# A change to a kernel

A Trainium2 kernel in raw Bass. Each change is traced through the code before it is run; then its result is given, and at the end why.

## The inputs

The reference program's inputs, by name, type and shape:

~~~text
L0_attn_x: float32 [16, 256, 256]
L0_attn_W_in: float32 [9248, 256]
L0_attn_conv_w: float32 [512, 1, 4]
L0_attn_conv_b: float32 [512]
L0_attn_A_log: float32 [32]
L0_attn_D_param: float32 [512]
L0_attn_dt_bias: float32 [32]
L0_attn_W_out: float32 [256, 512]
L0_ffn_gate_w: float32 [8, 256]
L0_ffn_w_up: float32 [704, 256]
L0_ffn_w_gate: float32 [704, 256]
L0_ffn_w_down: float32 [256, 704]
L0_ffn_up_A: float32 [8, 16, 256]
L0_ffn_up_B: float32 [8, 704, 16]
L0_ffn_gate_A: float32 [8, 16, 256]
L0_ffn_gate_B: float32 [8, 704, 16]
L0_ffn_down_A: float32 [8, 16, 704]
L0_ffn_down_B: float32 [8, 256, 16]
~~~

## The kernel

This version passes the check below. Parts that the changes do not touch are left out, as marked.

~~~python
import math
from contextlib import ExitStack
import concourse.bass as bass
from concourse import mybir
F32 = mybir.dt.float32
F32R = mybir.dt.float32r
ACT = mybir.ActivationFunctionType
ALU = mybir.AluOpType
AX_X = mybir.AxisListType.X
P = 128
SEQS, SEQ, DM = 16, 256, 256
TOK = SEQS * SEQ
TILES = TOK // P
KT = DM // P
H, HD, N = 32, 16, 128
DI = H * HD
CT = DI // P
TAPS = 4
GH = 4
GROUPS = H // GH
GCH = GH * HD
CPS = SEQ // P
BLK = 512
NBLK = TOK // BLK
TPB = BLK // P
E, R = 8, 16
# ... lines 27 to 32 left out
def f32(ap):
    return ap.bitcast(F32)
class Scope:
    over = []
    def __init__(self, nc, ctx, stage):
        self.nc, self.ctx, self.stage = nc, ctx, stage
    def sb(self, name, shape, dt=F32):
        return self.ctx.enter_context(self.nc.sbuf_tensor(f"{self.stage}_{name}", shape, dt))
    def bank(self, name):
        return self.ctx.enter_context(self.nc.psum_tensor(f"{self.stage}_{name}", [P, 512], F32))
    def sem(self, name):
        made = self.nc.alloc_semaphore(f"{self.stage}_{name}")
        self.over.append(made)
        return made
# ... lines 47 to 50 left out
def at_least(eng, sem, value):
    if not isinstance(value, int) or value > 0:
        eng.wait_ge(sem, value)
def finish_moments(v, st, mean, rstd, stats_done, step, var_ready, root_done, rstd_done):
    v.wait_ge(stats_done, TILES)
    v.tensor_tensor(mean[:], st[:, :, 1], st[:, :, 4], ALU.add).then_inc(step, 1)
    v.tensor_tensor(rstd[:], st[:, :, 1], st[:, :, 4], ALU.subtract).then_inc(step, 1)
# ... lines 58 to 64 left out
    v.tensor_scalar(rstd[:], rstd[:], EPS, None, ALU.add).then_inc(var_ready, 1)
    v.wait_ge(root_done, 1)
    v.reciprocal(rstd[:], rstd[:]).then_inc(rstd_done, 1)
    v.wait_ge(rstd_done, 1)
def stage_load_and_moments(nc, d, keep):
    with ExitStack() as ctx:
# ... lines 71 to 76 stand in the diff
        block = ctx.enter_context(nc.Block())
        @block.sync
# ... lines 79 to 85 stand in the diff
                v.wait_ge(x_in[c], 16)
                for t in range(4 * c, 4 * c + 4):
                    v.bn_stats(st[:, t, :], x_sb[:, t, :]).then_inc(stats_done, 1)
# ... lines 89 to 102 stand in the diff
        ident = sc.sb("ident", [P, P])
        xn = [sc.sb(f"xn{k}", [P, CPS, DM]) for k in range(2)]
        vbuf = [sc.sb(f"vbuf{k}", [P, CT, TAPS - 1 + SEQ]) for k in range(2)]
        acc = [sc.sb(f"acc{k}", [P, CT, SEQ]) for k in range(2)]
        vs = [sc.sb(f"vs{k}", [P, CT, SEQ]) for k in range(2)]
        vtok = [sc.sb(f"vtok{k}", [P, CPS, DI]) for k in range(2)]
        ps_t = [sc.bank(f"ps_t{k}") for k in range(2)]
# ... lines 110 to 117 stand in the diff
            sc.sem(n) for n in ("v_done", "v_evac", "dt_done", "dt_evac", "conv_step", "silu_done"))
        vt_done, vtok_c0, vtok_c1 = (sc.sem(n) for n in ("vt_done", "vtok_c0", "vtok_c1"))
        vT_out = [sc.sem(f"vT_out{k}") for k in range(2)]
        vtok_out = [sc.sem(f"vtok_out{k}") for k in range(2)]
        PC = CT - 1
# ... lines 123 to 125 left out
        pconv_step = sc.sem("pconv_step")
        block = ctx.enter_context(nc.Block())
# ... lines 128 to 133 left out
            for s in range(SEQS - 2, SEQS + 3):
                slot(s, s % 2)
        def live(n):
            return not isinstance(n, int) or 0 <= n < SEQS
        def starts(s):
# ... lines 139 to 147 stand in the diff
                m = s - 2
                if live(m):
                    sp.wait_ge(silu_done, m + 1)
                    sp.dma_start(vT_view[:, :, bass.ds(m * SEQ, SEQ)], vs[k][:]).then_inc(vT_out[k], 16)
                if live(m - 1):
                    sp.wait_ge(vtok_c0, m)
                    sp.wait_ge(vtok_c1, m)
                    sp.dma_start(d["val"][bass.ds(m - 1, 1)].rearrange("s p c q -> p (s c) q"), vtok[1 - k][:]
                                 ).then_inc(vtok_out[1 - k], 16)
            slots(sp, slot)
            keep["stores"] = [(vT_out[k], 16 * (SEQS // 2)) for k in range(2)] + [
# ... lines 159 to 165 stand in the diff
            def slot(s, k):
                n, j = s - 1, 1 - k
                if live(n):
                    for tap in range(TAPS - 1):
                        if tap == 0:
                            pool.wait_ge(v_evac, 2 * n + 2)
                        at_least(pool, pconv_step, PSTEPS * n + 2 * tap)
                        pool.tensor_tensor(tapped[:], vbuf[j][:, PC, tap:tap + SEQ],
                                           taps[:, PC, tap:tap + 1].broadcast_to([P, SEQ]), ALU.mult
                                           ).then_inc(pconv_step, 1)
                        pool.wait_ge(pconv_step, PSTEPS * n + 2 * tap + 1)
                        pool.tensor_tensor(acc[j][:, PC, :], acc[j][:, PC, :], tapped[:], ALU.add
                                           ).then_inc(pconv_step, 1)
            slots(pool, slot)
        @block.tensor
        def _(pe):
            pe.wait_ge(small_in, 64)
            def slot(s, k):
                n, o = s - 1, s - 3
                if starts(s):
                    at_least(pe, xlo_done, s - 1)
                    pe.wait_ge(xn_ready, s + 1)
                    for kt in range(KT):
                        for c in range(CPS):
                            last = pe.transpose(ps_t[k][:, kt * SEQ + c * P:kt * SEQ + (c + 1) * P],
# ... lines 191 to 198 stand in the diff
                        at_least(pe, v_evac, 2 * n + b - 1)
                        for ct in (2 * b, 2 * b + 1):
                            out = ps_v[b][:, (ct % 2) * SEQ:(ct % 2 + 1) * SEQ]
                            ch = slice(ct * P, (ct + 1) * P)
                            for kt in range(KT):
                                last = three_passes(pe, out, w_h[:, kt, ch], w_l[:, kt, ch],
                                                    xh[:, kt, cols], xl[:, kt, cols],
                                                    kt == 0, kt == KT - 1)
                        last.then_inc(v_done, 1)
                    at_least(pe, dt_evac, n)
                    for kt in range(KT):
                        last = three_passes(pe, ps_dt[:, 0:SEQ], w_h[:, kt, DI:], w_l[:, kt, DI:],
                                            xh[:, kt, cols], xl[:, kt, cols], kt == 0, kt == KT - 1)
                    last.then_inc(dt_done, 1)
                if live(o):
                    pe.wait_ge(silu_done, o + 1)
                    for c, evac in ((0, vtok_c0), (1, vtok_c1)):
                        at_least(pe, evac, o)
                        for ct in range(CT):
                            last = pe.transpose(ps_o[c][:, ct * P:(ct + 1) * P],
                                                vs[1 - k][:, ct, c * P:(c + 1) * P], ident[:])
                        last.then_inc(vt_done, 1)
# ... lines 221 to 229 stand in the diff
                if starts(s):
                    act.wait_ge(tr_done, s + 1)
                    act.activation(xh[:, :, bass.ds(s * SEQ, SEQ)],
                                   ps_t[k][:].rearrange("p (a b) -> p a b", a=KT), ACT.Copy
                                   ).then_inc(xhi_done, 1)
                if live(n):
# ... lines 236 to 239 left out
                    for b in range(2):
                        act.wait_ge(v_done, 2 * n + b + 1)
                        act.activation(vbuf[j][:, 2 * b:2 * b + 2, TAPS - 1:],
                                       ps_v[b][:].rearrange("p (a b) -> p a b", a=2), ACT.Copy)
                        for ct in (2 * b, 2 * b + 1):
                            last = act.activation(acc[j][:, ct, :], ps_v[b][:, (ct % 2) * SEQ:(ct % 2 + 1) * SEQ],
                                                  ACT.Identity, bias=conv_b[:, ct:ct + 1],
                                                  scale=taps[:, ct, TAPS - 1:TAPS])
                        last.then_inc(v_evac, 1)
                    act.wait_ge(dt_done, n + 1)
                    rows = slice(H * j, H * (j + 1))
                    act.activation(dt_raw[rows, bass.ds((n - j) * (SEQ // 2), SEQ)], ps_dt[rows, 0:SEQ],
                                   ACT.Identity, bias=dt_bias[rows, 0:1]).then_inc(dt_evac, 1)
                if live(m):
# ... lines 254 to 257 left out
                    act.activation(vs[k][:], acc[k][:], ACT.Silu).then_inc(silu_done, 1)
                if live(m - 1):
                    o, kk = m - 1, 1 - k
                    act.wait_ge(vt_done, 2 * o + 1)
                    at_least(act, vtok_out[kk], 8 * (o - kk))
                    act.activation(vtok[kk][:, 0, :], ps_o[0][:], ACT.Copy).then_inc(vtok_c0, 1)
# ... lines 264 to 272 stand in the diff
                    t = s * CPS + c
                    last = v.tensor_scalar(xn[k][:, c, :], x_sb[:, bass.ds(t, 1), :], mean[:, bass.ds(t, 1)],
                                           rstd[:, bass.ds(t, 1)], ALU.subtract, ALU.mult)
                last.then_inc(xn_ready, 1)
            def slot(s, k):
                n = s - 1
                if starts(s):
                    v.wait_ge(xhi_done, s + 1)
                    cols = bass.ds(s * SEQ, SEQ)
                    v.tensor_tensor(xl[:, :, cols], ps_t[k][:].rearrange("p (a b) -> p a b", a=KT),
                                    f32(xh[:, :, cols]), ALU.subtract).then_inc(xlo_done, 1)
                if starts(s + 1):
                    normalise(s + 1, 1 - k)
                if live(n):
                    j = 1 - k
                    v.wait_ge(v_evac, 2 * n + 2)
                    for tap in range(TAPS - 1):
                        for ct in range(PC):
                            if tap:
                                v.wait_ge(conv_step, STEPS * n + PC * (tap - 1) + ct + 1)
                            v.scalar_tensor_tensor(acc[j][:, ct, :], vbuf[j][:, ct, tap:tap + SEQ],
                                                   taps[:, ct, tap:tap + 1], acc[j][:, ct, :],
                                                   ALU.mult, ALU.add).then_inc(conv_step, 1)
                if live(s - 3):
                    o, kk = s - 3, 1 - k
                    v.wait_ge(vt_done, 2 * o + 2)
# ... lines 299 to 304 stand in the diff
        sc = Scope(nc, ctx, "dec")
        dt, cumT = keep["dt"], keep["cumT"]
        az, ex, cum, carry = (sc.sb(n, [2 * H, TOK // 2]) for n in ("az", "ex", "cum", "carry"))
        a_log, na, ident = sc.sb("a_log", [2 * H, 1]), sc.sb("na", [2 * H, 1]), sc.sb("ident", [2 * H, 2 * H])
        ps = [sc.bank(f"ps{b}") for b in range(2)]
        small_in, ones, carry_ready, a_exp, na_done = (
            sc.sem(n) for n in ("small_in", "ones", "carry_ready", "a_exp", "na_done"))
        az_done, ex_done, ln_done, sp_done, ld_done, cum_done, tr_done, cumT_done, cum_out = (
            sc.sem(n) for n in ("az_done", "ex_done", "ln_done", "sp_done", "ld_done", "cum_done",
                                "tr_done", "cumT_done", "cum_out"))
        CH = 4
        W = TOK // 2 // CH
        HALF = TOK // 4 // P
        part = [slice(c * W, (c + 1) * W) for c in range(CH)]
        block = ctx.enter_context(nc.Block())
        @block.sync
        def _(sp):
            sp.dma_start(a_log[:], d["a_log"]).then_inc(small_in, 16)
            sp.dma_start(ident[:], d["ident"][0:2 * H, 0:2 * H]).then_inc(small_in, 16)
            by_parity = d["cum"].rearrange("h (s two l) -> two h s l", two=2, l=SEQ)
            pairs = W // SEQ
            for c in range(CH):
                sp.wait_ge(cum_done, c + 1)
                for odd in range(2):
                    sp.dma_start(by_parity[odd][:, c * pairs:(c + 1) * pairs, :],
                                 cum[odd * H:(odd + 1) * H, part[c]].rearrange("h (s l) -> h s l", l=SEQ)
                                 ).then_inc(cum_out, 16)
            for stored, value in keep["stores"]:
                sp.wait_ge(stored, value)
            sp.wait_ge(cum_out, 32 * CH)
        @block.gpsimd
        def _(pool):
            pool.memset(carry[:], 1.0).then_inc(ones, 1)
            pool.wait_ge(ones, 1)
            pool.memset(carry[:].rearrange("h (s l) -> h s l", l=SEQ)[:, :, 0:1], 0.0).then_inc(carry_ready, 1)
        @block.scalar
        def _(act):
            for c in range(CH):
                act.wait_ge(az_done, c + 1)
                act.activation(ex[:, part[c]], az[:, part[c]], ACT.Exp).then_inc(ex_done, 1)
            act.wait_ge(small_in, 32)
            act.activation(na[:], a_log[:], ACT.Exp).then_inc(a_exp, 1)
            for c in range(CH):
                act.wait_ge(ex_done, c + 1)
                act.activation(ex[:, part[c]], ex[:, part[c]], ACT.Ln, bias=1.0).then_inc(ln_done, 1)
            act.wait_ge(na_done, 1)
            for c in range(CH):
                act.wait_ge(sp_done, c + 1)
                act.activation(dt[:, part[c]], dt[:, part[c]], ACT.Copy, scale=na[:, 0:1]).then_inc(ld_done, 1)
# ... lines 354 to 378 left out
        def _(pe):
            pe.wait_ge(small_in, 32)
            for b in range(2):
                for t in range(HALF):
                    col = (b * HALF + t) * P
                    if col % W == 0:
                        pe.wait_ge(cum_done, col // W + 1)
                    last = pe.transpose(ps[b][:, t * 2 * H:(t + 1) * 2 * H], cum[:, col:col + P], ident[:])
                last.then_inc(tr_done, 1)
def stage_mixer(nc, d, keep):
    with ExitStack() as ctx:
        sc = Scope(nc, ctx, "mix")
        xh, xl, cumT = (keep[n] for n in ("xh", "xl", "cumT"))
        mask = sc.sb("mask", [P, P])
        weights = Weights(sc, "gate", [("w", keep["wg_h"], keep["wg_l"],
                                        [((slice(None), slice(None), slice(None)), d["w_gate"])])])
        w_raw = [sc.sb(f"w_raw{j}", [P, KT, 2 * N]) for j in range(GH)]
        w_h = [sc.sb(f"w_h{j}", [P, KT, 2 * N], F32R) for j in range(GH)]
        w_l = [sc.sb(f"w_l{j}", [P, KT, 2 * N], F32R) for j in range(GH)]
# ... lines 398 to 400 left out
        d_param = sc.sb("d_param", [GCH, GROUPS])
# ... lines 402 to 415 left out
        small_in, zeroed = sc.sem("small_in"), sc.sem("zeroed")
        vT_in = [sc.sem(f"vT_in{k}") for k in range(2)]
        dv_done, ylo_done, yhi_done = sc.sem("dv_done"), sc.sem("ylo_done"), sc.sem("yhi_done")
        w_in = [sc.sem(f"w_in{j}") for j in range(GH)]
        cum_in = [sc.sem(f"cum_in{k}") for k in range(2)]
        v_in = [sc.sem(f"v_in{k}") for k in range(2)]
        y_out = [sc.sem(f"y_out{k}") for k in range(2)]
        w_hi, w_lo = sc.sem("w_hi"), sc.sem("w_lo")
        dif_done, msk_done, vh_done, vp_done = (
            sc.sem(n) for n in ("dif_done", "msk_done", "vh_done", "vp_done"))
        p_done, bh_done, bl_done, c_done, exp_done = (
            sc.sem(n) for n in ("p_done", "bh_done", "bl_done", "c_done", "exp_done"))
        mt_done, mh_done, ml_done, pv_done, y_evac = (
            sc.sem(n) for n in ("mt_done", "mh_done", "ml_done", "pv_done", "y_evac"))
        ITERS = GROUPS * SEQS
        UNITS = GH * ITERS
        block = ctx.enter_context(nc.Block())
# ... lines 433 to 455 left out
                        iteration(g * SEQS + s, g, s, k)
                end_of_group(g)
            for i in range(ITERS, ITERS + 4):
                iteration(i, GROUPS - 1, i, i % 2)
        def live(n, end):
# ... lines 461 to 468 stand in the diff
                    sp.dma_start(w_raw[j][:], d["w_bc"][bass.ds((g % GROUPS) * GH + j, 1)].rearrange("h p k n -> p (h k) n")
                                 ).then_inc(w_in[j], 16)
            def iteration(i, g, s, k):
                if live(i, ITERS):
                    at_least(sp, msk_done, i - 1)
# ... lines 474 to 476 left out
                    sp.dma_start(vst[k][:], d["val"][bass.ds(s, 1), :, :, bass.ds(g * GCH, GCH)]
# ... lines 478 to 482 left out
                    sp.wait_ge(y_evac, i - 2)
                    sp.dma_start(d["y"][bass.ds(i - 3, 1)].rearrange("i c l -> (i c) l"), yst[1 - k][:]
                                 ).then_inc(y_out[1 - k], 16)
            def next_weights(g):
                load_weights(g + 1)
# ... lines 488 to 493 stand in the diff
            for j in range(GH):
                sp.wait_ge(w_in[j], 16 * (GROUPS + 1))
        @block.gpsimd
        def _(pool):
            for k in range(2):
                pool.memset(f32(vp[k][:]), 0.0).then_inc(zeroed, 1)
            weights.zero(pool)
            pool.wait_ge(zeroed, 2)
            pool.wait_ge(small_in, 32)
            def diag(k, part):
                return bass.AP(vp[k], part * GCH, [[CPS * GH * P, P], [GH * P, CPS], [P + HD, GH], [1, HD]])
            def iteration(i, g, s, k):
                if live(i, ITERS):
                    pool.wait_ge(cum_in[k], 8 * (i - k) + 16)
                    at_least(pool, mt_done, GH * (i - 1))
                    for c in range(CPS):
                        row = cumT[:, bass.ds(s * CPS + c, 1), bass.ds(g * GH, GH)].rearrange("p o h -> p (o h)")
                        w = SEQ if c == 0 else P
                        pool.tensor_tensor(dec[k][:, :, c * SEQ:c * SEQ + w], cum[k][:, :, c * P:c * P + w],
                                           row.unsqueeze(2).broadcast_to([P, GH, w]), ALU.subtract
# ... lines 514 to 518 left out
                    pool.tensor_tensor(tri, tri, mask[:].unsqueeze(1).unsqueeze(1).broadcast_to([P, GH, 2, P]),
# ... lines 520 to 523 left out
                    pool.tensor_tensor(diag(k, 1), v4, diag(k, 0).bitcast(F32), ALU.subtract
                                       ).then_inc(vp_done, 1)
            walk(pool, iteration)
        @block.tensor
        def _(pe):
            pe.wait_ge(zeroed, 2)
            def iteration(i, g, s, k):
                cols = None
                for j in range(GH):
                    t = i * GH + j
                    if live(i, ITERS):
                        pe.wait_ge(w_lo, g * GH + j + 1)
                        at_least(pe, bl_done, t - 3)
                        cols = bass.ds(s * SEQ, SEQ)
                        for b in range(2):
                            for kt in range(KT):
# ... lines 540 to 572 left out
        def _(act):
            act.wait_ge(small_in, 32)
            def split_weights(g, j):
                act.wait_ge(w_in[j], g * 16 + 16)
                act.activation(w_h[j][:], w_raw[j][:], ACT.Copy).then_inc(w_hi, 1)
            def last(i, g, s, k):
                iteration(i, g, s, k, True)
            def iteration(i, g, s, k, last=False):
                if live(i - 2, ITERS):
                    act.wait_ge(pv_done, GH * (i - 1))
                    at_least(act, y_evac, i - 2)
                    act.activation(y_lo[:], ps_y[k][GCH:, 0:SEQ], ACT.Copy).then_inc(ylo_done, 1)
                for j in range(GH):
                    t = i * GH + j
                    if live(t - 3, UNITS):
# ... lines 588 to 590 left out
                        act.activation(m_h[r][:], m_f[(j + 1) % 2][:], ACT.Copy).then_inc(mh_done, 1)
                    if live(i, ITERS):
# ... lines 593 to 597 left out
                        act.activation(bc_h[j % 2][:], ps_p[j][:], ACT.Copy).then_inc(bh_done, 1)
# ... lines 599 to 612 left out
        def _(v):
            def split_weights(g, j):
                v.wait_ge(w_hi, g * GH + j + 1)
                v.tensor_tensor(w_l[j][:], w_raw[j][:], f32(w_h[j][:]), ALU.subtract).then_inc(w_lo, 1)
# ... lines 617 to 654 left out
class Weights:
    def __init__(self, sc, name, items):
        self.items = items
        self.raws = [sc.sb(f"{name}_{label}", list(hi.shape)) for label, hi, _, _ in items]
        self.loaded = [sc.sem(f"{name}_{label}_loaded") for label, _, _, _ in items]
        self.zeroed, self.hi_done, self.lo_done = (
            sc.sem(f"{name}_{n}") for n in ("zeroed", "hi_done", "lo_done"))
    def zero(self, pool):
        for raw in self.raws:
            pool.memset(raw[:], 0.0).then_inc(self.zeroed, 1)
    def load(self, sp):
        for i, (_, _, _, loads) in enumerate(self.items):
            sp.wait_ge(self.zeroed, i + 1)
            for where, src in loads:
                sp.dma_start(self.raws[i][where], src).then_inc(self.loaded[i], 16)
    def split_hi(self, act, first=0, end=None):
        for i, (_, hi, _, loads) in list(enumerate(self.items))[first:end]:
            act.wait_ge(self.loaded[i], 16 * len(loads))
            act.activation(hi[:], self.raws[i][:], ACT.Copy).then_inc(self.hi_done, 1)
    def split_lo(self, eng):
        for i, (_, hi, lo, _) in enumerate(self.items):
            eng.wait_ge(self.hi_done, i + 1)
            eng.tensor_tensor(lo[:], self.raws[i][:], f32(hi[:]), ALU.subtract).then_inc(self.lo_done, 1)
def stage_mixer_out(nc, d, keep):
    with ExitStack() as ctx:
        sc = Scope(nc, ctx, "out")
# ... lines 681 to 684 left out
        weights = Weights(sc, "w", [("out", wo_h, wo_l, [(every, d["w_out"])])])
# ... lines 686 to 692 left out
        y_in = [sc.sem(f"y_in{k}") for k in range(2)]
        g_done, sg_done, u_done, uh_done, ul_done = (
            sc.sem(n) for n in ("g_done", "sg_done", "u_done", "uh_done", "ul_done"))
        o_done, x_done, stats_done, step, var_ready, root_done, rstd_done, x_out = (
            sc.sem(n) for n in ("o_done", "x_done", "stats_done", "step", "var_ready", "root_done",
                                "rstd_done", "x_out"))
        block = ctx.enter_context(nc.Block())
# ... lines 700 to 710 left out
        def _(sp):
            weights.load(sp)
            y_view = d["y"].rearrange("(c f s) r l -> f r c s l", c=CT, f=2)
            def slot(n, k):
                if live(n):
                    at_least(sp, ul_done, CT * (n - 1))
                    for half in range(2):
                        rows = slice(half * GCH, (half + 1) * GCH)
                        for ct in range(CT):
                            sp.dma_start(yb[k][rows, ct, :].rearrange("p (s l) -> p s l", l=SEQ),
                                         y_view[half, :, ct, bass.ds(n * 2, 2), :]).then_inc(y_in[k], 16)
                if live(n - 2):
                    sp.wait_ge(x_done, 2 * (n - 1))
                    sp.dma_start(d["x1"][:, bass.ds((n - 2) * TPB, TPB), :],
                                 x_sb[:, bass.ds((n - 2) * TPB, TPB), :]).then_inc(x_out, 16)
            slots(sp, slot)
            sp.wait_ge(x_out, 16 * NBLK)
        @block.tensor
        def _(pe):
            def slot(n, k):
# ... lines 731 to 740 left out
                if live(m):
                    if isinstance(n, int) and n == 1:
                        pe.wait_ge(weights.lo_done, 1)
                    pe.wait_ge(ul_done, CT * n)
# ... lines 745 to 755 left out
        def _(act):
            weights.split_hi(act)
            def slot(n, k):
                if live(n):
                    for ct in range(CT):
                        act.wait_ge(g_done, CT * n + ct + 1)
                        at_least(act, u_done, CT * (n - 1) + ct + 1)
                        act.activation(sg[ct][:], ps_g[ct][:], ACT.Silu).then_inc(sg_done, 1)
                    for ct in range(CT):
                        act.wait_ge(u_done, CT * n + ct + 1)
                        at_least(act, o_done, 2 * (n - 1))
                        act.activation(u_h[k][:, ct, :], yb[k][:, ct, :], ACT.Copy).then_inc(uh_done, 1)
            slots(act, slot)
            act.wait_ge(var_ready, 1)
            act.activation(rstd[:], rstd[:], ACT.Sqrt).then_inc(root_done, 1)
        @block.gpsimd
        def _(pool):
            weights.zero(pool)
            def slot(n, k):
                if live(n):
                    pool.wait_ge(y_in[k], 64 * (n - k) + 128)
                    for ct in range(CT):
                        pool.wait_ge(sg_done, CT * n + ct + 1)
                        pool.tensor_tensor(yb[k][:, ct, :], yb[k][:, ct, :], sg[ct][:], ALU.mult
                                           ).then_inc(u_done, 1)
            slots(pool, slot)
        @block.vector
        def _(v):
            weights.split_lo(v)
            def slot(n, k):
                m = n - 1
                if live(n):
                    for ct in range(CT):
                        v.wait_ge(uh_done, CT * n + ct + 1)
                        v.tensor_tensor(u_l[k][:, ct, :], yb[k][:, ct, :], f32(u_h[k][:, ct, :]), ALU.subtract
                                        ).then_inc(ul_done, 1)
                if live(m):
                    for b in range(2):
                        v.wait_ge(o_done, 2 * m + b + 1)
                        two = bass.ds(m * TPB + 2 * b, 2)
                        v.tensor_tensor(x_sb[:, two, :], ps_o[b][:].rearrange("p (q d) -> p q d", q=2),
                                        x_sb[:, two, :], ALU.add).then_inc(x_done, 1)
                    for q in range(TPB):
                        v.wait_ge(x_done, 2 * m + q // 2 + 1)
                        one = bass.ds(m * TPB + q, 1)
                        v.bn_stats(st[:, one, :].rearrange("p o s -> p (o s)"),
                                   x_sb[:, one, :].rearrange("p o d -> p (o d)")).then_inc(stats_done, 1)
            slots(v, slot)
            finish_moments(v, st, mean, rstd, stats_done, step, var_ready, root_done, rstd_done)
def stage_route(nc, d, keep, expert_weights):
    with ExitStack() as ctx:
        sc = Scope(nc, ctx, "rt")
        x_sb, mean, rstd = keep["x"], keep["mean"], keep["rstd"]
        wr_h, wr_l = (sc.sb(n, [P, KT, P], F32R) for n in ("wr_h", "wr_l"))
        weights = Weights(sc, "w", [("route", wr_h, wr_l, [((slice(None), slice(None), slice(0, E)), d["w_route"])])]
                          + expert_weights)
        ident = sc.sb("ident", [P, P])
# ... lines 813 to 829 left out
        small_in = sc.sem("small_in")
        xn_ready, tr_done, hi_done, lo_done, l_done, lT_done, lt_done, lg_done = (
            sc.sem(n) for n in ("xn_ready", "tr_done", "hi_done", "lo_done", "l_done", "lT_done",
                                "lt_done", "lg_done"))
        x2_out = [sc.sem(f"x2_out{k}") for k in range(2)]
        step, top_done, topT_done, mx_done, soft_exp, soft_done, hotT_done, hot_copied, out = (
            sc.sem(n) for n in ("step", "top_done", "topT_done", "mx_done", "soft_exp", "soft_done",
                                "hotT_done", "hot_copied", "out"))
        block = ctx.enter_context(nc.Block())
# ... lines 839 to 855 left out
        def _(sp):
            sp.dma_start(ident[:], d["ident"]).then_inc(small_in, 16)
            sp.dma_start(rank[:], d["rank"]).then_inc(small_in, 16)
            weights.load(sp)
            def slot(n, k):
                if live(n):
                    sp.wait_ge(hi_done, n + 1)
                    sp.dma_start(d["x2h"][bass.ds(n, 1)].rearrange("n p k l -> p (n k) l"), f32(x2h[k][:])
                                 ).then_inc(x2_out[k], 16)
                    sp.wait_ge(lo_done, n + 1)
                    sp.dma_start(d["x2l"][bass.ds(n, 1)].rearrange("n p k l -> p (n k) l"), f32(x2l[k][:])
                                 ).then_inc(x2_out[k], 16)
            slots(sp, slot)
            sp.wait_ge(hot_copied, 1)
            for b in range(4):
                sp.dma_start(d["hot"][:, b * 8 * P:(b + 1) * 8 * P].rearrange("q (t l) -> t q l", t=8),
                             hotT[:, b, :]).then_inc(out, 16)
            sp.wait_ge(soft_done, 1)
            sp.dma_start(d["soft"].rearrange("r (s l) -> (r s) l", l=SEQ), soft[:]).then_inc(out, 16)
            sp.wait_ge(out, 5 * 16)
            for k in range(2):
                sp.wait_ge(x2_out[k], 32 * (NBLK // 2))
        @block.tensor
        def _(pe):
            pe.wait_ge(small_in, 32)
            def slot(n, k):
# ... lines 882 to 890 left out
                if live(m):
                    if isinstance(n, int) and n == 1:
                        pe.wait_ge(weights.lo_done, 1)
# ... lines 894 to 917 left out
        def _(pool):
            weights.zero(pool)
            weights.split_lo(pool)
        @block.scalar
        def _(act):
            weights.split_hi(act, 0, 1)
            def slot(n, k):
                m = n - 1
                if live(n):
                    act.wait_ge(tr_done, n + 1)
                    at_least(act, x2_out[k], 16 * (n - k))
                    at_least(act, l_done, n - 1)
                    for kt in range(KT):
                        last = act.activation(x2h[k][:, kt, :], ps_t[k][kt][:], ACT.Copy)
                    last.then_inc(hi_done, 1)
                if live(m):
                    act.wait_ge(l_done, m + 1)
                    at_least(act, lt_done, m - 1)
                    act.activation(lgT[1 - k][:], ps_l[:], ACT.Copy).then_inc(lT_done, 1)
            slots(act, slot, lambda first, end: weights.split_hi(act, first, end))
            act.wait_ge(mx_done, 1)
            act.activation(soft[:], ps_top[0:2 * SEQS, 0:SEQ], ACT.Exp, bias=mx[:, 0:1],
                           accum_out=tot[:, 0:1]).then_inc(soft_exp, 1)
            act.wait_ge(hotT_done, 1)
            act.activation(hotT[:].rearrange("p b l -> p (b l)"), ps_hot[:], ACT.Copy).then_inc(hot_copied, 1)
        @block.vector
        def _(v):
            v.wait_ge(small_in, 32)
# ... lines 946 to 970 left out
            for r in range(2):
# ... lines 972 to 974 left out
                v.tensor_copy(top[:, :, r, :].rearrange("p c s -> p s c"),
                              best[:].rearrange("p (s c) -> p s c", c=CPS)).then_inc(top_done, 1)
# ... lines 977 to 1006 left out
def expert_weights(xh, xl, d):
# ... lines 1008 to 1016 left out
    al = slice(None)
# ... lines 1018 to 1031 left out
def stage_experts(nc, d, w):
    with ExitStack() as ctx:
        sc = Scope(nc, ctx, "ffn")
# ... lines 1035 to 1058 left out
        x2_in, msk_in, w_in, x1_in, out_done = (
            [sc.sem(f"{n}{k}") for k in range(2)] for n in ("x2_in", "msk_in", "w_in", "x1_in", "out_done"))
        ax_done, mdif_done, amf_done, amh_done, aml_done = (
            sc.sem(n) for n in ("ax_done", "mdif_done", "amf_done", "amh_done", "aml_done"))
        ug0_done, ug1_done, s0_done, s1_done, p0_done, p1_done = (
            sc.sem(n) for n in ("ug0_done", "ug1_done", "s0_done", "s1_done", "p0_done", "p1_done"))
        chf_done, chh_done, chl_done, mixf_done, mixh_done, mixl_done, da_done = (
            sc.sem(n) for n in ("chf_done", "chh_done", "chl_done", "mixf_done", "mixh_done", "mixl_done",
                                "da_done"))
        zp_done, zf_done, zh_done, zl_done, fin_done, fin_evac = (
            sc.sem(n) for n in ("zp_done", "zf_done", "zh_done", "zl_done", "fin_done", "fin_evac"))
        STEPS = NBLK * HT
        block = ctx.enter_context(nc.Block())
# ... lines 1072 to 1084 left out
        def live(n, end):
            return not isinstance(n, int) or 0 <= n < end
        @block.sync
        def _(sp):
            def load(n, k):
                cols = bass.ds(n * BLK, BLK)
                at_least(sp, ug0_done, HT * (n - 1))
                for dst, src in ((x2h, "x2h"), (x2l, "x2l")):
                    sp.dma_start(f32(dst[k][:]), d[src][bass.ds(n, 1)].rearrange("n p k l -> p (n k) l")
                                 ).then_inc(x2_in[k], 16)
                at_least(sp, zp_done, 2 * (n - 1))
                for r in range(2):
                    sp.dma_start(msk[k][:, r, :], d["hot"][r * E:(r + 1) * E, cols].unsqueeze(1)
                                 .broadcast_to([E, R, BLK])).then_inc(msk_in[k], 16)
                at_least(sp, chf_done, 2 * HT * (n - 1))
                sp.dma_start(wbc[k][:], d["soft"][:, cols].partition_broadcast(P)).then_inc(w_in[k], 16)
# ... lines 1101 to 1103 left out
                    sp.dma_start(d["out"][bass.ds(n * 2 + b, 1)].rearrange("s (c p) d -> p (s c) d", p=P),
                                 xo[k][:, 2 * b:2 * b + 2, :]).then_inc(out_done[k], 16)
            def load_x1(n, k):
                at_least(sp, out_done[k], 16 * (n - k))
                sp.dma_start(xo[k][:], d["x1"][:, bass.ds(n * TPB, TPB), :]).then_inc(x1_in[k], 16)
            for n in range(2):
# ... lines 1110 to 1123 stand in the diff
            for k in range(2):
                sp.wait_ge(out_done[k], 16 * NBLK)
        @block.tensor
        def _(pe):
            def a_x(n, k):
                pe.wait_ge(x2_in[k], 16 * (n - k) + 32)
                for b, (w_h, w_l) in enumerate(((au_h, au_l), (ag_h, ag_l))):
                    at_least(pe, fin_evac, 2 * (n - 2) + b + 1)
                    at_least(pe, amf_done, 4 * n)
                    for kt in range(KT):
                        last = three_passes(pe, ps_a[b][:], w_h[:, kt, :], w_l[:, kt, :],
                                            x2h[k][:, kt, :], x2l[k][:, kt, :], kt == 0, kt == KT - 1)
                    last.then_inc(ax_done, 1)
            def output(n, k):
                pe.wait_ge(mixl_done, HT * (n + 1))
                pe.wait_ge(zl_done, n + 1)
                for b in range(2):
                    for q in (2 * b, 2 * b + 1):
                        tok = slice(q * P, (q + 1) * P)
# ... lines 1143 to 1148 left out
            def step(n, h, k):
# ... lines 1150 to 1156 left out
                hid = slice(h * P, (h + 1) * P)
                if live(c, STEPS):
                    j = h % 2
                    for out, w_h, w_l, b_h, b_l, a, read in (
# ... lines 1161 to 1163 left out
                        for kt in range(KT):
                            three_passes(pe, out[:], w_h[:, kt, hid], w_l[:, kt, hid],
# ... lines 1166 to 1193 left out
        def _(act):
            def split_am(n, k, parts):
                for a in parts:
                    act.wait_ge(amf_done, 4 * n + a + 1)
                    at_least(act, ug1_done, HT * (n - 1))
                    act.activation(am_h[k][:, a, :], am_f[a % 2][:], ACT.Copy).then_inc(amh_done, 1)
            def step(n, h, k):
                c = n * HT + h
                j = h % 2
                if live(c - 2, STEPS):
                    for r in range(2):
                        act.wait_ge(chf_done, 2 * (c - 2) + r + 1)
                        at_least(act, da_done, c - 3)
                        act.activation(ch_h[r][j][:], ch_f[r][j][:], ACT.Copy).then_inc(chh_done, 1)
                if h == 3 and live(n - 1, NBLK):
                    act.wait_ge(zf_done, n)
                    at_least(act, fin_done, 2 * (n - 1))
                    act.activation(z_h[:], z_f[0][:], ACT.Copy).then_inc(zh_done, 1)
# ... lines 1212 to 1215 left out
                if live(c - 4, STEPS):
# ... lines 1217 to 1220 left out
                    act.activation(mix_h[:, hh, :], mix_f[mix_slot(h, k)][:], ACT.Copy).then_inc(mixh_done, 1)
# ... lines 1222 to 1232 left out
        def _(pool):
# ... lines 1234 to 1238 left out
            def step(n, h, k):
# ... lines 1240 to 1245 left out
                if live(c - 1, STEPS):
# ... lines 1247 to 1249 left out
                    if h == 1:
                        pool.wait_ge(w_in[kk], 8 * (nn - kk) + 16)
# ... lines 1252 to 1262 left out
        def _(v):
            def masked_ax(n, k, parts):
                for a in parts:
                    b = a % 2
                    mask = msk[k][:, 0, :] if a < 2 else mdif[:]
# ... lines 1268 to 1275 left out
            def step(n, h, k):
                c = n * HT + h
                j = h % 2
                if live(c - 2, STEPS):
                    for r in range(2):
                        v.wait_ge(chh_done, 2 * (c - 2) + r + 1)
                        v.tensor_tensor(ch_l[r][j][:], ch_f[r][j][:], f32(ch_h[r][j][:]), ALU.subtract
# ... lines 1283 to 1304 left out
                if h == 3 and live(n - 1, NBLK):
                    v.wait_ge(zh_done, n)
                    v.tensor_tensor(z_l[:], z_f[0][:], f32(z_h[:]), ALU.subtract).then_inc(zl_done, 1)
                if live(c - 4, STEPS):
                    hh = (h - 4) % HT
                    v.wait_ge(mixh_done, c - 3)
                    v.tensor_tensor(mix_l[:, hh, :], mix_f[mix_slot(h, k)][:], f32(mix_h[:, hh, :]), ALU.subtract
# ... lines 1312 to 1322 left out
def program(nc, d):
    before = len(Scope.over)
    with ExitStack() as whole:
        sm = Scope(nc, whole, "m")
        keep = {"xh": sm.sb("xh", [P, KT, TOK], F32R), "xl": sm.sb("xl", [P, KT, TOK], F32R)}
        with ExitStack() as ctx:
# ... lines 1329 to 1339 stand in the diff
                nc.all_engine_barrier()
                for n in ("wg_h", "wg_l"):
                    keep[n] = Scope(nc, mix, "g").sb(n, [P, KT, DI], F32R)
                stage_mixer(nc, d, keep)
                stage_mixer_out(nc, d, keep)
            w, items = expert_weights(keep["xh"], keep["xl"], d)
            stage_route(nc, d, keep, items)
        stage_experts(nc, d, w)
def kernel(**inputs):
# ... lines 1349 to 1353 left out
    bc = w[2 * DI:2 * DI + 2 * H * N].reshape(2, H, N, KT, P)
    def by_k(m):
        return np.ascontiguousarray(m.T.reshape(-1, P, m.shape[0]).transpose(1, 0, 2))
    arrays = {
        "x": a["attn_x"],
        "w_val": by_k(w[:DI]),
        "w_gate": by_k(w[DI:2 * DI]),
        "w_dt": by_k(np.tile(w[2 * DI + 2 * H * N:], (2, 1))),
        "w_bc": np.ascontiguousarray(bc.transpose(1, 4, 3, 0, 2)).reshape(H, P, KT, 2 * N),
        "taps": np.ascontiguousarray(a["attn_conv_w"].reshape(CT, P, TAPS).transpose(1, 0, 2)),
        "conv_b": np.ascontiguousarray(a["attn_conv_b"].reshape(CT, P).T),
        "d_param": np.ascontiguousarray(a["attn_D_param"].reshape(GROUPS, GCH).T),
        "dt_bias": np.tile(a["attn_dt_bias"], 2).reshape(2 * H, 1),
        "a_log": np.tile(a["attn_A_log"], 2).reshape(2 * H, 1),
# ... lines 1368 to 1378 left out
        "ident": np.eye(P, dtype=np.float32),
        "rank": np.ascontiguousarray(np.broadcast_to(np.arange(E, 0, -1, dtype=np.float32), (P, E))),
        "mask": np.where(np.arange(P)[None, :] >= np.arange(P)[:, None], 0.0, NEG).astype(np.float32),
# ... lines 1382 to 1394 left out
~~~

## The check

Each version is built for the chip and then run in the instruction-level simulator with its race detector on. The run must end, and the outputs must be finite and agree with the reference within bounds. A version can fail by a data race, a semaphore race, a deadlock, NaN or inf, wrong values, a read of memory that it has not written, or a refusal by the build. The simulator fills memory that was never written with NaN and refuses most reads of bytes that still belong to an earlier tile.

## Change 1, to the kernel above

~~~diff
--- before.py
+++ after.py
@@ -71,6 +71,10 @@
         sc = Scope(nc, ctx, "ln1")
         x_sb, mean, rstd = keep["x"], keep["mean"], keep["rstd"]
         st = sc.sb("st", [P, TILES, 6])
+        al = slice(None)
+        weights = Weights(sc, "w", [("val", keep["wv_h"], keep["wv_l"],
+                                     [((al, al, slice(0, DI)), d["w_val"]),
+                                      ((al, al, slice(DI, DI + 2 * H)), d["w_dt"])])])
         x_in = [sc.sem(f"x_in{c}") for c in range(8)]
         stats_done, step, var_ready, root_done, rstd_done = (
             sc.sem(n) for n in ("stats_done", "step", "var_ready", "root_done", "rstd_done"))
@@ -79,7 +83,13 @@
         def _(sp):
             xv = d["x"].rearrange("s (c p) d -> p (s c) d", p=P)
             for c in range(8):
+                if c == 4:
+                    weights.load(sp)
                 sp.dma_start(x_sb[:, 4 * c:4 * c + 4, :], xv[:, 4 * c:4 * c + 4, :]).then_inc(x_in[c], 16)
+        @block.gpsimd
+        def _(pool):
+            weights.zero(pool)
+            weights.split_lo(pool)
         @block.vector
         def _(v):
             for c in range(8):
@@ -89,14 +99,14 @@
             finish_moments(v, st, mean, rstd, stats_done, step, var_ready, root_done, rstd_done)
         @block.scalar
         def _(act):
+            weights.split_hi(act)
             act.wait_ge(var_ready, 1)
             act.activation(rstd[:], rstd[:], ACT.Sqrt).then_inc(root_done, 1)
 def stage_values(nc, d, keep):
     with ExitStack() as ctx:
         sc = Scope(nc, ctx, "val")
         x_sb, mean, rstd, xh, xl, dt_raw = (keep[n] for n in ("x", "mean", "rstd", "xh", "xl", "dt"))
-        w_raw = sc.sb("w_raw", [P, KT, DI + P])
-        w_h, w_l = (sc.sb(n, [P, KT, DI + P], F32R) for n in ("w_h", "w_l"))
+        w_h, w_l = keep["wv_h"], keep["wv_l"]
         taps = sc.sb("taps", [P, CT, TAPS])
         conv_b = sc.sb("conv_b", [P, CT])
         dt_bias = sc.sb("dt_bias", [2 * H, 1])
@@ -110,8 +120,7 @@
         ps_v = [sc.bank(f"ps_v{k}") for k in range(2)]
         ps_dt = sc.bank("ps_dt")
         ps_o = [sc.bank(f"ps_o{k}") for k in range(2)]
-        small_in, w_in, w_hi, w_lo, pad_ready = (
-            sc.sem(n) for n in ("small_in", "w_in", "w_hi", "w_lo", "pad_ready"))
+        small_in, pad_ready = sc.sem("small_in"), sc.sem("pad_ready")
         xn_ready, tr_done, xhi_done, xlo_done = (
             sc.sem(n) for n in ("xn_ready", "tr_done", "xhi_done", "xlo_done"))
         v_done, v_evac, dt_done, dt_evac, conv_step, silu_done = (
@@ -139,9 +148,7 @@
             return not isinstance(s, int) or s < SEQS
         @block.sync
         def _(sp):
-            sp.dma_start(w_raw[:, :, 0:DI], d["w_val"]).then_inc(w_in, 16)
-            sp.dma_start(w_raw[:, :, DI:DI + 2 * H], d["w_dt"]).then_inc(w_in, 16)
-            for dst, src in ((taps, "taps"), (conv_b, "conv_b"), (dt_bias, "dt_bias"), (ident, "ident")):
+            for dst, src in ((ident, "ident"), (taps, "taps"), (conv_b, "conv_b"), (dt_bias, "dt_bias")):
                 sp.dma_start(dst[:], d[src]).then_inc(small_in, 16)
             vT_view = d["vT"].rearrange("(c p) l -> p c l", p=P)
             def slot(s, k):
@@ -159,7 +166,6 @@
                 (vtok_out[k], 16 * (SEQS // 2)) for k in range(2)]
         @block.gpsimd
         def _(pool):
-            pool.memset(w_raw[:, :, DI + 2 * H:], 0.0).then_inc(pad_ready, 1)
             for k in range(2):
                 pool.memset(vbuf[k][:, :, 0:TAPS - 1], 0.0).then_inc(pad_ready, 1)
             pool.wait_ge(small_in, 64)
@@ -191,8 +197,6 @@
                                                 xn[k][:, c, kt * P:(kt + 1) * P], ident[:])
                     last.then_inc(tr_done, 1)
                 if live(n):
-                    if isinstance(s, int) and s == 1:
-                        pe.wait_ge(w_lo, 1)
                     pe.wait_ge(xlo_done, n + 1)
                     cols = bass.ds(n * SEQ, SEQ)
                     for b in range(2):
@@ -221,9 +225,7 @@
             slots(pe, slot)
         @block.scalar
         def _(act):
-            act.wait_ge(w_in, 32)
-            act.wait_ge(pad_ready, 3)
-            act.activation(w_h[:], w_raw[:], ACT.Copy).then_inc(w_hi, 1)
+            act.wait_ge(pad_ready, 2)
             act.wait_ge(small_in, 64)
             def slot(s, k):
                 n, m = s - 1, s - 2
@@ -264,9 +266,6 @@
             slots(act, slot)
         @block.vector
         def _(v):
-            v.wait_ge(w_hi, 1)
-            v.tensor_tensor(w_l[:], w_raw[:], f32(w_h[:]), ALU.subtract).then_inc(w_lo, 1)
-            v.wait_ge(small_in, 64)
             def normalise(s, k):
                 at_least(v, tr_done, s - 1)
                 for c in range(CPS):
@@ -299,6 +298,7 @@
                     at_least(v, vtok_out[kk], 8 * (o - kk))
                     v.tensor_copy(vtok[kk][:, 1, :], ps_o[1][:]).then_inc(vtok_c1, 1)
             normalise(0, 0)
+            v.wait_ge(small_in, 64)
             slots(v, slot)
 def stage_decay(nc, d, keep):
     with ExitStack() as ctx:
@@ -461,8 +461,6 @@
             return not isinstance(n, int) or 0 <= n < end
         @block.sync
         def _(sp):
-            sp.dma_start(mask[:], d["mask"]).then_inc(small_in, 16)
-            sp.dma_start(d_param[:], d["d_param"]).then_inc(small_in, 16)
             def load_weights(g):
                 for j in range(GH):
                     at_least(sp, w_lo, g * GH + j - GH + 1)
@@ -488,6 +486,8 @@
                 if isinstance(g, int):
                     weights.load(sp)
             load_weights(0)
+            sp.dma_start(mask[:], d["mask"]).then_inc(small_in, 16)
+            sp.dma_start(d_param[:], d["d_param"]).then_inc(small_in, 16)
             walk(sp, iteration, next_weights)
             for k in range(2):
                 sp.wait_ge(y_out[k], 16 * (ITERS // 2))
@@ -1110,14 +1110,14 @@
                 load(n, n)
                 load_x1(n, n)
             for n in range(2, 4):
+                load(n, n % 2)
                 store(n - 2, n % 2)
-                load(n, n % 2)
                 load_x1(n, n % 2)
             with sp.Fori(2, NBLK // 2) as q:
                 for k in range(2):
                     n = q * 2 + k
+                    load(n, k)
                     store(n - 2, k)
-                    load(n, k)
                     load_x1(n, k)
             for n in range(NBLK - 2, NBLK):
                 store(n, n % 2)
@@ -1329,11 +1329,13 @@
             sc = Scope(nc, ctx, "k")
             keep.update(x=sc.sb("x", [P, TILES, DM]), mean=sc.sb("mean", [P, TILES]),
                         rstd=sc.sb("rstd", [P, TILES]))
-            stage_load_and_moments(nc, d, keep)
             with ExitStack() as mix:
                 keep["cumT"] = Scope(nc, mix, "c").sb("cumT", [P, TILES, H])
                 with ExitStack() as early:
                     keep["dt"] = Scope(nc, early, "e").sb("dt", [2 * H, TOK // 2])
+                    for n in ("wv_h", "wv_l"):
+                        keep[n] = Scope(nc, early, "v").sb(n, [P, KT, DI + P], F32R)
+                    stage_load_and_moments(nc, d, keep)
                     stage_values(nc, d, keep)
                     stage_decay(nc, d, keep)
                 nc.clear_and_free_semaphores(Scope.over[before:])
~~~

### Trace

1. The hunks, in order.
 - ln1 gains `weights = Weights(sc, "w", ...)`: raw [128, 2, 640] and semaphores loaded, zeroed, hi_done, lo_done.
 - sync calls `weights.load(sp)` at c == 4. A gpsimd block runs `zero` and `split_lo`, and scalar runs `split_hi`.
 - Values drops w_raw, w_in, w_hi, w_lo and takes `keep["wv_h"]`, `keep["wv_l"]`.
 - Values reorders the small DMAs. It drops the pad memset, PE's `w_lo` wait, the split on ACT and the split on DVE. The pad_ready threshold goes from 3 to 2.
 - Values moves `v.wait_ge(small_in, 64)` after `normalise(0, 0)`.
 - The mixer loads mask and d_param after `load_weights(0)`.
 - Experts puts `load(n)` before `store(n - 2)`.
 - `program` allocates wv_h and wv_l in `early` and calls ln1 inside it.

2. The weight chain in ln1. Pool: `pool.memset(raw[:], 0.0).then_inc(self.zeroed, 1)`, zeroed = 1. SP issues x chunks 0 to 3, waits zeroed ≥ 1, then issues two DMAs of 16 each, so loaded = 32. ACT waits `16 * len(loads)` = 32, copies, hi_done = 1. Pool waits hi_done ≥ 1 and subtracts into lo. The memset precedes both DMAs through the semaphore, and both DMAs precede both readers. The Trainium skill's DMA page says only the full 16 per DMA means the data landed; 32 is the whole sum of both, so no partial count can meet it.

3. Shapes. `by_k(w[:DI])` is [128, 2, 512] into columns 0:512. The tiled w_dt has 64 rows, so [128, 2, 64] goes into 512:576. Columns 576:640 stay at the memset zero. Every byte of raw is written before the copy, so wv_h and wv_l are fully written; PE's `w_h[:, kt, DI:]` reads 128 written columns. The split on gpsimd has SBUF operands only, and `weights.split_lo(pool)` in route has the same operand form with F32R outputs.

4. Can a cycle form in ln1? SP waits for Pool's first instruction, which waits for nothing. Chunks 4 to 7 follow. waits for x_in and, in `finish_moments`, for its own semaphores and ACT's root_done; ACT waits only for loaded and then var_ready. DVE raises var_ready before it waits for root_done, so none of these waits closes a cycle.

5. Does PE in values read wv_l before Pool finishes it? The removed `pe.wait_ge(w_lo, 1)` has no replacement in the stage, and lo_done has no waiter. The end of `nc.Block()` must order it. The code already depends on that order in the same form: route splits the expert weights on ACT and Pool, and experts' `a_x` on PE reads au_h and au_l behind x2_in, fin_evac and amf_done, none of which ACT or Pool raises for those weights. Likewise, tensors of one stage reuse the bytes of the previous stage. So a block's end orders compute engines across stages. In-flight DMAs are a separate matter (`keep["stores"]` shows this), but both weight DMAs are consumed through loaded before the block ends.

6. The waits removed from values. pad_ready: only the two vbuf memsets remain, total 2, and ACT waits 2. DVE and Pool read the vbuf padding after v_evac, which ACT raises after that wait. small_in: four DMAs still sum to 64, and PE, ACT and Pool each wait 64 before use. DVE's `normalise(0, 0)` reads x_sb, mean and rstd and writes xn[0]; its `at_least(v, tr_done, -1)` does nothing. taps first enter DVE in `slots`, behind the moved wait. No read precedes its load.

7. mean and rstd are now read sooner in values, with no weight split ahead of them on DVE. The last DVE lines of ln1 are `reciprocal(...).then_inc(rstd_done, 1)` and `v.wait_ge(rstd_done, 1)`, and mean was written several waited steps earlier. x_sb chunks were each waited for through x_in[c] on DVE.

8. Space and lifetime. xh and xl take 65536 bytes per partition, x 32768, dt 8192, cumT 4096, wv 10240. Values loses w_raw (5120) and is smaller than before; decay grows by 10240 to about 154 KiB of some 208. wv is freed with `early`, and the mixer follows `nc.all_engine_barrier()`. Names v_wv_h, ln1_w_val and the new semaphores are distinct; semaphore count is +4 −3.

9. Mixer. For g = 0, `at_least(sp, w_lo, j - 3)` has values -3 to 0, so none waits. mask and d_param are then issued unconditionally; ACT and Pool still wait small_in ≥ 32. The order of issue carries no dependency.

10. Experts: does the earlier `load(n)` overwrite something that only the store's wait protected? The store's waits are in left-out lines 1101 to 1103. The load's own waits for n = 2 are ug0_done ≥ HT, zp_done ≥ 2, chf_done ≥ 2·HT; for n = 4 they are 3·HT, 6, 6·HT; for n = 7 6·HT, 12, 12·HT. Each covers every tile up to n - 2, the previous user of slot k.

11. Are those the last readers? x2h and x2l are read in `a_x` and in the base product, whose group ends in ug0; ug1 follows with the mask difference (`mdif`) per the names, and its exact lines are left out. msk is read by masked_ax, by mdif and by the z products. zp_done counts two per tile while zf_done counts one (`act.wait_ge(zf_done, n)`), and z_f is a list copied from z_f[0]; that fits zp as the two masked products and zf as their sum. On that reading zp_done follows the last msk read. wbc is waited for by Pool in the step that makes chf, and chf_done counts two per step. The printed counts thus make `load` self-sufficient; the deciding writers of zp and chf are left out.

12. Semaphores in experts. PE's wait for x2_in[k] is 16·(n - k) + 32, e.g. 64 for n = 2. The new increments begin only after ug0 of n - 2, hence after PE's previous wait on that semaphore. w_in and msk_in follow chf and zp in the same way. out_done is touched only by store, load_x1 and the final wait, and the mutual order of store and load_x1 is kept.

13. load(4) waits for tile 2 work, which needs load(2) and possibly load(3), both issued earlier on SP. store(2) raises only out_done, whose waiters are SP's load_x1(4) and the final wait. So nothing that load(4) needs hangs on store(2). The peeled n = 2, 3 and the loop n = 4 to 7 behave alike, and the final stores are unchanged.

14. Weighing. The riskiest new access is the DMA of `load(n)` into msk[k] without the store's wait in front; `at_least(sp, zp_done, 2 * (n - 1))` closes it, on the reading in step 11. Second is PE's first read of wv_l, ordered by the block's end. No fault follows from the printed lines, so the forecast is a pass.

Verdict before the run: it passes the check (chance of passing: 85 in 100).

### Result

The version failed with a data race.

~~~text
RaceCondition: Single-core race (core 0)
WRITE(dec_carry) without proper synchronization with prior op READ(val_vs1) that updates val_vT_out1 to 128, but this WRITE only waited on val_vT_out1 >= 112. The prior op is SDMA packets on HWDGE queue of SP (qSPDynamicHW) engines 0,1,2,3,4,5,6,7,8,9,10,11,12,13,14,15 (#43 on engine 0).
Prior Instruction I-216 :  SP DMACopy wait:S[val_silu_done]>=16 out=[dt.float32@vT_scratch_set+3840:[[4096, 128], [524288, 4], [1, 256]]] in=[dt.float32@val_vs1_set:[[1024, 128], [256, 4], [1, 256]]] queue=qSPDynamicHW mode=Copy oob_is_err=True cce_op=AluOpType.bypass single_packet=False ant_dge_precooked=True  update:S[val_vT_out1]+=16
Current Instruction I-1470 :  PL Memset out=[dt.float32@dec_carry_set:[[2048, 64], [1, 2048]]] mode=Const constant=1065353216  update:S[dec_ones]++1
~~~

## Trying a fix

Pool's `memset(carry[:], 1.0)` in decay overwrites `val_vs1` while SP's vT store of sequence 15 (offset 3840 = 15·256) may still read it. The store raises `val_vT_out1` to 128; the memset is ordered only behind 112, seven of its eight stores. Values leaves its last stores in flight, and SP waits for `keep["stores"]` only at decay's end. Dropping w_raw, w_h and w_l from values moves vs down 15360 bytes: stacked in printed order, vs1 starts near byte 25300 and carry spans 24576 to 32768. Cum and carry also meet vs0; carry and the small tensors meet vtok0. So all four store semaphores must be waited for before decay writes. The end of SP's values block covers every decay engine at once; a Pool wait alone would miss SP's own loads.

~~~diff
--- before.py
+++ after.py
@@ -165,4 +165,6 @@
             keep["stores"] = [(vT_out[k], 16 * (SEQS // 2)) for k in range(2)] + [
                 (vtok_out[k], 16 * (SEQS // 2)) for k in range(2)]
+            for stored, value in keep["stores"]:
+                sp.wait_ge(stored, value)
         @block.gpsimd
         def _(pool):
@@ -330,6 +332,4 @@
                                  cum[odd * H:(odd + 1) * H, part[c]].rearrange("h (s l) -> h s l", l=SEQ)
                                  ).then_inc(cum_out, 16)
-            for stored, value in keep["stores"]:
-                sp.wait_ge(stored, value)
             sp.wait_ge(cum_out, 32 * CH)
         @block.gpsimd
~~~

Each of the four semaphores receives eight increments of 16, so 128 is reachable, and the stores wait on nothing in decay. SP then reaches the block's end only after every store has landed, and decay reuses the bytes behind that end, as mixer and route already do with their closing waits. No space changes. The remaining risk is a second fault hidden behind this one, most likely in the reordered expert loads, whose deciding lines are partly left out. Chance of passing: 86 in 100.

The patched version passed the check.

The pass confirms that finishing the stores before decay cures this race; the patched version was not run on a chip. "All four store semaphores must be waited for" is too strong: `vtok1` starts at 33460 unpadded, past decay's end at 33032, so `vtok_out1` needed no wait before decay's writes. The last `vtok1` store must still be complete before the mixer, which loads `d["val"]`; the wait at decay's end gave that. The patch adds more order than needed: all of decay, `az` and `ex` included, gives up its overlap with the last stores.

## Why change 1 failed

A compute engine's write over bytes that a DMA may still be reading must be ordered behind that DMA's completion, for example by a wait for its full count. Before the change the offsets protected these lines: both stages start at one address, and `vs0` lay at 36532, padding aside, above decay's end at 33032. A chip is exposed too: the Trainium skill's DMA page names the completion semaphore, at its full count, as the ordering that a kernel author has. Corruption would depend on timing; not run.

The trace in hindsight. Step 8 went wrong. It found "Values loses w_raw (5120) and is smaller than before" and checked only total space, names, the semaphore count and when `wv` is freed. It took a smaller stage for harmless, and never asked which values tensor then lies under which decay tensor.

Step 5 had the needed rule: it called in-flight DMAs "a separate matter (`keep["stores"]` shows this)", but applied it only to the two weight DMAs. The list itself names `vT_out` and `vtok_out`, whose last waits were SP's in `stage_decay`, after `carry` is written.

Step 8's "about 154 KiB" is also off: the printed tensors come to 154120 bytes, about 150.5 KiB. Step 14 inherits the omission by ranking `msk[k]` and `wv_l` as the riskiest accesses. Its "No fault follows from the printed lines" is false, since the printed shapes and `keep["stores"]` give the overlap.

To carry over. When a change adds, removes or moves allocations in a stage that leaves DMAs in flight at its end, or in a stage that runs before they are waited for, recompute the byte offsets of the tensors that those DMAs touch against the later stage's tensors, even if a stage got smaller. Where they meet, the write must be ordered behind the DMA, for example by a wait for its full count.
